# A change to a kernel

A Trainium2 kernel in raw Bass. Each change is traced through the code before it is run; then its result is given, and at the end why.

## The inputs

From the reference program:

~~~python
kernel_name = 'mk_gnn_ffn_d1_gnn_r8_6a3e82'
~~~

The reference program's inputs, by name, type and shape:

~~~text
x: float32 [6250, 256]
src: int32 [200000]
dst: int32 [200000]
edge_attr_16: float32 [200000, 16]
edge_attr_4: float32 [200000, 4]
L0_gnn_W_n: float32 [256, 256]
L0_gnn_attn_l: float32 [8, 32, 4]
L0_gnn_attn_r: float32 [8, 32, 4]
L0_gnn_attn_m: float32 [8, 16, 4]
L0_ffn_router_w: float32 [8, 256]
L0_ffn_w1: float32 [8, 682, 256]
L0_ffn_w2: float32 [8, 256, 682]
L0_ffn_w3: float32 [8, 682, 256]
~~~

## The kernel

This version passes the check below. Parts that the changes do not touch are left out, as marked.

~~~python
import concourse.bass as bass
from concourse import mybir
from contextlib import ExitStack
F32 = mybir.dt.float32
I32 = mybir.dt.int32
BF16 = mybir.dt.bfloat16
ALU = mybir.AluOpType
ACT = mybir.ActivationFunctionType
AX = mybir.AxisListType
ds = bass.ds
P = 128
NODES, DIM = 6250, 256
EDGES = 200000
HEADS, HDIM, T, F = 8, 32, 4, 16
# ... lines 15 to 22 left out
CHUNK = 100
CHUNKS = COLS // CHUNK
RC = 4 + T + F
G = 2
ITEM = G * P
QI = 4
QT = QI * G
NI = 16
BT = NI * G
QUADS = NI // QI
BATCHES = -(-((EDGES + BLOCKS * (ITEM - 1)) // ITEM + 1) // NI)
ITEMS = BATCHES * NI
PAD = 5 * 64
NO_NODE = 8192
BIG = 2.0 ** 100
PW = HEADS * (HDIM + 1)
FD = PW + HT
KC = DIM // P
HCH = -(-HID // P)
HLAST = HID - (HCH - 1) * P
HALF = HID // 2
W13 = 2 * HID
TILES = (2 * NODES + EXPERTS * (P - 1)) // P
SLOT_TILES = TILES + 2
ROUNDS = BATCHES // 2
PER_ROUND = 2 * (2 * QUADS + 10)
LAG = 18
FILL = -(-SLOT_TILES // (ROUNDS - 2))
assert ROUNDS * 2 == BATCHES and EP * COLS == EDGES and PAD >= ITEM + 1 and NI * HEADS == P
BC = 7
EARLY = 5
assert BLOCKS % BC == 0 and TILES % BC == 0
class Steps:
    def __init__(self, eng, sem):
        self.eng, self.sem, self.base, self.n = eng, sem, 0, 0
    def loop(self, i, per, first=0):
        assert self.per is None
        self.start, self.first, self.i, self.per, self.n = self.base, first, i, per, 0
    def end(self, rounds):
        assert self.n == self.per, (self.n, self.per)
        self.base, self.n, self.per = self.start + rounds * self.per, 0, None
    per = None
    def __call__(self, ins):
        ins.then_inc(self.sem, 1)
        self.n += 1
        if self.per is None:
            self.base += 1
            self.n = 0
            self.eng.wait_ge(self.sem, self.base)
        else:
            self.eng.wait_ge(self.sem, self.i * self.per + (self.start - self.first * self.per + self.n))
def wait_apart(eng, sem, value, tick):
    eng.wait_ge(sem, value)
    eng.sem_inc(tick, 1)
def flat(ap):
    return ap.rearrange("p a n -> p (a n)")
def join_stats(dve, step, stats, mv, tmp, var_ok):
    mean = [stats[:, :, 1], stats[:, :, 4]]
    dve.tensor_tensor(tmp[:, :, 0], mean[0], mean[1], ALU.subtract)
    dve.tensor_tensor(tmp[:, :, 1], stats[:, :, 2], stats[:, :, 5], ALU.add)
    step(dve.tensor_tensor(mv[:, :, 0], mean[0], mean[1], ALU.add))
    dve.tensor_scalar(mv[:, :, 0], mv[:, :, 0], 0.5, None, ALU.mult)
    step(dve.scalar_tensor_tensor(tmp[:, :, 0], tmp[:, :, 0], 0.25, tmp[:, :, 0], ALU.mult, ALU.mult))
    dve.scalar_tensor_tensor(mv[:, :, 1], tmp[:, :, 1], 1.0 / DIM, tmp[:, :, 0], ALU.mult, ALU.add).then_inc(var_ok, 1)
# ... lines 87 to 89 left out
def gnn_moe_kernel(nc, x, src, dst, edge16, edge4, w_n, attn_l, attn_r, attn_m, router_w, w1, w2, w3, out):
# ... lines 91 to 102 left out
    with ExitStack() as ctx:
# ... lines 104 to 113 left out
        def sb(stack, name, shape, dt=F32):
            return stack.enter_context(nc.sbuf_tensor(name, shape, dt))
        def ps(stack, name, shape):
            return stack.enter_context(nc.psum_tensor(name, shape, F32))
# ... lines 118 to 134 left out
        def take(n, count):
            at = [work[:, taken[0] + c * n:taken[0] + (c + 1) * n] for c in range(count)]
            taken[0] += n * count
            assert taken[0] <= (BLOCKS + 1) * PW
# ... lines 139 to 151 left out
        with ExitStack() as st:
# ... lines 153 to 168 left out
            ps_w = ps(st, "ps_w", [P, 512])
            ps_t = [ps(st, f"ps_t{i}", [P, 512]) for i in range(2)]
            ps_f = [ps(st, f"ps_f{i}", [P, 512]) for i in range(2)]
# ... lines 172 to 179 left out
            with nc.Block() as block:
                @block.gpsimd
                def _(pool):
# ... lines 183 to 203 left out
                def _(sp):
# ... lines 205 to 252 left out
                def _(act):
# ... lines 254 to 264 left out
                    act.copy(wn_t[:, 0, :], ps_w[:, 0:DIM])
                    act.copy(wn_t[:, 1, :], ps_w[:, DIM:2 * DIM]).then_inc(wt_sb, 1)
                    act.wait_ge(wlr_ps, 1)
                    for k in range(KC):
                        act.copy(wall[:, k, DIM:DIM + 2 * HT], ps_t[k][:, 0:2 * HT])
                    act.copy(rt[:, :, :], ps_f[0][:, 0:KC * EXPERTS].rearrange("p (k e) -> p k e", k=KC)).then_inc(wall_ok, 1)
                    act.wait_ge(var_ok, 1)
                    act.activation(rstd[:, :], mv[:, :, 1], ACT.Sqrt, bias=eps[:, 0:1]).then_inc(std_ok, 1)
                    def copy_xt(b, u):
                        act.wait_ge(xt_ps, b + 1)
                        act.copy(xt[:, u, :, :], ps_t[u][:, 0:KC * P].rearrange("p (k n) -> p k n", k=KC)).then_inc(xt_sb, 1)
# ... lines 276 to 278 left out
                    def pack(j, u):
# ... lines 280 to 284 left out
                        act.copy(to[:, :, 0], src_sb[0:EP, ds(c * CHUNK, CHUNK)])
                        act.copy(to[:, :, 1], dst_sb[0:EP, ds(c * CHUNK + 1, CHUNK)])
                        act.copy(to[:, :, 2], pen[0:EP, ds(c * CHUNK, CHUNK)])
                        act.copy(to[:, :, 4:4 + T], e4_st[u][0:EP, :].rearrange("p (t f) -> p t f", f=T))
                        act.copy(to[:, :, 4 + T:RC], e16_st[u][0:EP, :].rearrange("p (t f) -> p t f", f=F)).then_inc(rec_ok, 1)
# ... lines 290 to 309 left out
                def _(dve):
# ... lines 311 to 319 left out
                    dve.tensor_scalar(pen[:, :], pen[:, :], BIG, -BIG, ALU.mult, ALU.add).then_inc(pen_ok, 1)
                    def count(b):
                        dve.tensor_scalar(junk[:, :], dst_sb[:, 1:COLS + 1], thr[:, ds(b, 1)], 0.0, ALU.is_lt, ALU.add,
# ... lines 323 to 337 left out
                    def rows_out(b, u):
                        dve.wait_ge(f_ps, b + 1)
                        dve.tensor_copy(fo[:, u, 0:PW].rearrange("p (h d) -> p h d", h=HEADS)[:, :, 0:HDIM],
                                        ps_f[u][:, 0:DIM].rearrange("p (h d) -> p h d", h=HEADS))
                        dve.tensor_copy(fo[:, u, PW:FD], ps_f[u][:, DIM:DIM + HT])
# ... lines 343 to 364 left out
                def _(pe):
# ... lines 366 to 411 left out
        with ExitStack() as st:
# ... lines 413 to 426 left out
            ps_c = ps(st, "ps_c", [P, 512])
            ps_b = ps(st, "ps_b", [P, 1024])
            blk_f = sb(st, "blk_f", [1, ITEMS])
            ps_wt = [ps(st, f"ps_wt{i}", [P, 1024]) for i in range(2)]
# ... lines 431 to 444 left out
            with nc.Block() as block:
                @block.sync
                def _(sp):
# ... lines 448 to 465 left out
                def _(pool):
# ... lines 467 to 486 left out
                def _(dve):
# ... lines 488 to 492 left out
                    dve_steps(dve.tensor_scalar(passed[:, :], steps_k[0:BLOCKS, :], nblk[:, :], 0.0, ALU.is_lt, ALU.add,
                                                accum_out=nit[:, :]))
                    dve.scalar_tensor_tensor(dq[:, :], nit[:, :], -float(ITEM), nblk[:, :], ALU.mult, ALU.add).then_inc(nit_ok, 1)
# ... lines 496 to 504 left out
                    for g in range(2):
                        at = slice(g * HI, (g + 1) * HI)
                        dve_steps(dve.scalar_tensor_tensor(start_f[:, at], w_iota[0:1, at], float(ITEM), ps_b[0:1, g * 512:g * 512 + HI],
                                                           ALU.mult, ALU.add))
# ... lines 509 to 511 left out
                def _(pe):
# ... lines 513 to 526 left out
                    with pe.Fori(0, EXPERTS // 2) as i:
                        for u in range(2):
                            pe.wait_ge(wrow_in[u], i * 80 + 80)
                            for n, outs in enumerate(weight_turns(u)):
                                pe.wait_ge(turned_sb, i * (2 * TURNS) + (u * TURNS + n + 1))
                                tile = ps_wt[(u * TURNS + n) % 2]
                                for o, w, rows in outs:
                                    k = rows.shape[0]
                                    last = pe.transpose(tile[0:w, o:o + k], rows, ident[0:k, 0:k])
                                last.then_inc(turned, 1)
                @block.scalar
                def _(act):
                    act.sem_inc(turned_sb, 2)
                    with act.Fori(0, EXPERTS // 2) as i:
                        for u in range(2):
                            act.wait_ge(out_free[u], i + 1)
                            for n in range(TURNS):
                                act.wait_ge(turned, i * (2 * TURNS) + (2 * TURNS + u * TURNS + n + 1))
                                tile = ps_wt[(u * TURNS + n) % 2]
                                if n < 2 * KC:
                                    m, k = divmod(n, KC)
                                    last = act.copy(w13o[u][:, k, m * HID:(m + 1) * HID], tile[:, 0:HID])
                                else:
                                    c = 2 * (n - 2 * KC)
                                    if c + 1 < HCH - 1:
                                        last = act.copy(w2o[u][:, c:c + 2, :],
                                                        tile[:, :].rearrange("p (c d) -> p c d", c=2)[:, :, 0:DIM])
                                    else:
                                        act.copy(w2o[u][:, c, :], tile[:, 0:DIM])
                                        last = act.copy(w2o[u][0:HLAST, c + 1, :], tile[0:HLAST, 512:512 + DIM])
                                last.then_inc(turned_sb, 1)
        start_ctx.close()
        with ExitStack() as st:
            rows = [sb(st, f"rows{w}", [P, BT, FD]) for w in range(2)]
# ... lines 561 to 568 left out
            pen_t = sb(st, "pen_t", [P, ITEM + 1])
            e16 = [sb(st, f"e16_{w}", [P, BT, F]) for w in range(2)]
            mask = [sb(st, f"mask{w}", [P, BT, T]) for w in range(2)]
            e16_t = [sb(st, f"e16_t{u}", [P, P]) for u in range(2)]
            hot_t = [sb(st, f"hot_t{u}", [P, QT, P]) for u in range(2)]
            hot = [sb(st, f"hot{u}", [P, QT, P]) for u in range(2)]
            neg_rel = [sb(st, f"neg_rel{w}", [P, BT]) for w in range(2)]
            neg_part = sb(st, "neg_part", [P, 1])
            term = sb(st, "term", [P, QT, HT])
            summed = sb(st, "summed", [P, BT, HEADS])
            score = sb(st, "score", [P, G, NI, HEADS])
            weight = sb(st, "weight", [P, BT, HEADS])
            top_t = sb(st, "top_t", [P, ITEM])
            item_sel = sb(st, "item_sel", [P, NI])
            head_sel = sb(st, "head_sel", [P, P])
            head_sel_t = sb(st, "head_sel_t", [P, NI, HEADS])
            ends = sb(st, "ends", [P, 3, NI])
            head_pen = sb(st, "head_pen", [P, NI])
            whole = sb(st, "whole", [P, 1])
            whole_h = sb(st, "whole_h", [HEADS, NI])
            links = sb(st, "links", [P, 36])
            drop = sb(st, "drop", [P, 1])
            drop_d = sb(st, "drop_d", [P, HEADS])
            picked = sb(st, "picked", [P, 2, NI])
# ... lines 593 to 611 stand in the diff
                return ap.rearrange("q (p j) -> q j p", j=G)[:, j, :]
            def tile_of(u, j):
                return u * G + j
            (prep_ok, stored, prep_ps, rows_ok, idx_ok, taken_ok, rel_ok, first_ok, far_ok, item_made, e16_ps, e16_sb, term_ps, term_used, scored, xs_ps,
             ends_ok, ends_ps, linked, carry_ps, tops_ok, back_ps, less_max, p_ok, exp_ok, less_ok, scale_ok, rescaled, msg_ok, square_ok, hot_ok,
             acc_done, added, fills3, e3_const) = map(sem, (
                 "prep_ok", "stored", "prep_ps", "rows_ok", "idx_ok", "taken_ok", "rel_ok", "first_ok", "far_ok", "item_made", "e16_ps", "e16_sb", "term_ps",
                 "term_used", "scored", "xs_ps", "ends_ok", "ends_ps", "linked", "carry_ps", "tops_ok", "back_ps", "less_max", "p_ok", "exp_ok",
                 "less_ok", "scale_ok", "rescaled", "msg_ok", "square_ok", "hot_ok", "acc_done", "added", "fills3", "e3_const"))
            pen_ok = sem("pen_turned")
            rec_in, dst_row_in, pen_in = ([sem(f"{n}{w}") for w in range(2)] for n in ("rec_in", "dst_row_in", "pen_in"))
            gathered = [sem(f"gathered{q}") for q in range(2 * QUADS)]
            def after(eng, s, value):
                if not isinstance(value, int) or value > 0:
                    eng.wait_ge(s, value)
            def after_apart(eng, s, value):
                if not isinstance(value, int) or value > 0:
                    wait_apart(eng, s, value, tick)
            def batches(i, w, per, off=0):
                return i * (2 * per) + (w * per + off)
            def is_batch(i, w, off=0):
                return not isinstance(i, int) or 0 <= i * 2 + w + off < BATCHES
            def quad(w, v, off):
                at = w * QUADS + v + off
                return at, at % (2 * QUADS), at // (2 * QUADS)
            def is_quad(i, at):
                return not isinstance(i, int) or 0 <= i * (2 * QUADS) + at < BATCHES * QUADS
            def item(w, v, u, off):
                at = w * NI + v * QI + u + off
                return at, at % (2 * NI)
            def is_item(i, at):
                return not isinstance(i, int) or 0 <= i * (2 * NI) + at < ITEMS
# ... lines 644 to 657 left out
            with nc.Block() as block:
                @block.sync
                def _(sp):
                    def load_records(batch, w):
                        for u in range(NI):
                            k0 = sp.value_load(start_i[0:1, ds(batch * NI + u, 1)], min_val=0, max_val=EDGES)
                            sp.dma_start(of_item(rec[w], u).rearrange("p j c -> p (j c)"),
                                         rec_d[ds(k0, ITEM), :].rearrange("(p j) c -> p (j c)", j=G)).then_inc(rec_in[w], 16)
# ... lines 666 to 672 left out
                    def targets(i, w):
                        after_apart(sp, item_made, batches(i, w, QUADS, QUADS))
# ... lines 675 to 685 left out
                            penalties(i, w)
                        if is_batch(i, w, 2):
                            targets(i, w)
                    load_records(0, 0)
                    all_slots(slot, sp)
                    sp.wait_ge(rec_in[0], 16 * NI * (BATCHES // 2 + 1))
                @block.gpsimd
                def _(pool):
                    def slot(i, w):
                        if not is_batch(i, w):
                            return
                        wait_apart(pool, idx_ok, batches(i, w, 1, 1), tick)
                        for u in range(NI):
                            after_apart(pool, acc_done, batches(i, w, NI, u - 2 * NI + 1))
                            for j in range(G):
                                t = tile_of(u, j)
                                pool.indirect_dma_start(rows[w][:, t, :], None, table,
                                                        bass.IndirectOffsetOnAxis(ap=idx[w][:, t:t + 1], axis=0)).then_inc(
                                                            gathered[w * QUADS + u // QI], 16)
                    all_slots(slot, pool)
                @block.tensor
                def _(pe):
                    def turn_e16(i, at, s, r):
# ... lines 709 to 715 stand in the diff
                        pe.wait_ge(e16_sb, k1)
                        after(pe, term_used, k1 - 2)
                        pe.matmul(ps_term[s % 2][:, 0:QT * HT], e16_t[s % 2][:, :], bm[:, :, :].rearrange("p t d -> p (t d)"), start=True, stop=False)
                        pe.wait_ge(item_made, k1)
                    def right_terms(i, at, s, u):
                        b = pe.value_load(blk_i[0:1, ds(i * (2 * NI) + (at * QI + u), 1)], min_val=0, max_val=BLOCKS)
                        for j in range(G):
                            t = u * G + j
                            last = pe.matmul(ps_term[s % 2][:, t * HT:(t + 1) * HT], hot_t[s % 2][:, t, :], flat(er[:, ds(b, 1), :]),
                                             start=False, stop=(t == QT - 1))
                        if u == QI - 1:
                            last.then_inc(term_ps, 1)
                    def sums(i, at, m):
                        k1 = i * (2 * NI) + (at + 1)
                        if m % NI == 0:
# ... lines 731 to 739 stand in the diff
                        after(pe, less_max, batches(i, w, 1))
                        wait_apart(pe, scored, batches(i, w, 1, 1), tick)
                        for j in range(G):
                            last = pe.transpose(in_tile(x_at, j), score[:, j, :, :].rearrange("p i h -> p (i h)"), ident[:, :])
                        last.then_inc(xs_ps, 1)
                    def item_ends(i, w):
                        if is_batch(i, w, 2):
                            pe.wait_ge(rows_ok, batches(i, w, 1, 3))
                        wait_apart(pe, ends_ok, batches(i, w, 1, 1), tick)
                        pe.matmul(ends_at, head_sel[:, :], ends[:, :, :], start=True, stop=True).then_inc(ends_ps, 1)
                    def carries(i, w):
                        wait_apart(pe, linked, batches(i, w, 1, 1), tick)
                        pe.matmul(carry_at, head_sel_t[:, :, :].rearrange("p i h -> p (i h)"),
                                  links[:, :].rearrange("p (c i) -> p c i", c=2)[:, :, 0:NI], start=True, stop=True)
                        pe.matmul(drop_at, ones[:, :], drop_d[:, :], start=True, stop=True).then_inc(carry_ps, 1)
                    def back(i, w):
                        wait_apart(pe, tops_ok, batches(i, w, 1, 1), tick)
                        for j in range(G):
                            last = pe.transpose(back_at[:, j * P:(j + 1) * P], in_tile(top_t[:, :], j), ident[:, :])
                        last.then_inc(back_ps, 1)
                    def turn_prep(i, w):
                        after(pe, less_ok, batches(i, w, 1))
                        wait_apart(pe, prep_ok, batches(i, w, 1, 3), tick)
                        pe.transpose(prep_at, prep_f[w][:, :], ident[:, :]).then_inc(prep_ps, 1)
                    def slot(i, w):
                        for v in range(QUADS):
                            at1, s1, r1 = quad(w, v, 1)
                            at2, s2, r2 = quad(w, v, 2)
                            for u in range(QI):
                                if is_quad(i, at1):
                                    if u == 0:
                                        edge_terms(i, at1, s1)
                                    right_terms(i, at1, s1, u)
                                if u == 1 and is_quad(i, at2):
                                    turn_e16(i, at2, s2, r2)
                                at, m = item(w, v, u, -LAG)
                                if is_item(i, at):
                                    sums(i, at, m)
                                if v == 2 and u == 2 and is_batch(i, w, 2):
                                    turn_prep(i, w)
                                if v == QUADS - 1 and is_batch(i, w):
                                    (turn_scores, item_ends, carries, back)[u](i, w)
                    all_slots(slot, pe)
                @block.scalar
                def _(act):
                    def copy_e16(i, at, s):
# ... lines 786 to 792 stand in the diff
                        after(act, term_ps, k1 - 2)
                        act.activation(hot_t[s % 2][:, :, :], dst_row[s // QUADS][:, s % QUADS * QT:(s % QUADS + 1) * QT, :], ACT.Square,
                                       bias=neg_part[:, 0:1]).then_inc(far_ok, 1)
                    def mark(i, at, s):
                        k1 = i * (2 * QUADS) + (at + 1)
                        act.wait_ge(far_ok, k1)
                        act.activation(hot_t[s % 2][:, :, :], hot_t[s % 2][:, :, :], ACT.Relu, bias=1.0, scale=-1.0).then_inc(item_made, 1)
                    def squares(i, at, m):
                        k1 = i * (2 * NI) + (at + 1)
                        if m % NI == 0:
                            act.wait_ge(rel_ok, i * 2 + (at // NI + 1))
                        after(act, acc_done, k1 - 2 * QI)
                        for j in range(G):
                            t = tile_of(m % NI, j)
                            act.activation(hot[m // QI % 2][:, t % QT, :], iota_row[:, :], ACT.Square, bias=neg_rel[m // NI][:, t:t + 1]).then_inc(square_ok, 1)
                    def one_hot(i, at, s):
                        k1 = i * (2 * QUADS) + (at + 1)
                        act.wait_ge(square_ok, i * (2 * QUADS * QT) + (at + 1) * QT)
                        act.activation(hot[s % 2][:, :, :], hot[s % 2][:, :, :], ACT.Relu, bias=1.0, scale=-1.0).then_inc(hot_ok, 1)
                    def exp_batch(i, w):
                        after(act, msg_ok, batches(i, w, NI, -NI))
                        act.wait_ge(less_max, batches(i, w, 1))
                        act.activation(p_at, weight[:, :, :], ACT.Exp, scale=1.0 / 3.0).then_inc(p_ok, 1)
                        in_rows = rows[1 - w][:, :, 0:PW].rearrange("p e (h d) -> p e h d", h=HEADS)[:, :, :, HDIM]
                        act.activation(in_rows, weight[:, :, :], ACT.Exp, scale=1.0 / 3.0).then_inc(exp_ok, 1)
                    def scales(i, w):
                        act.wait_ge(less_ok, batches(i, w, 1))
                        after(act, rescaled, batches(i, w, 1, -1))
                        act.activation(scale[:, :], less[:, :], ACT.Exp, scale=1.0 / 3.0).then_inc(scale_ok, 1)
                    def turn_penalties(i, w):
                        act.wait_ge(pen_in[w], i * 16 + 16)
                        after(act, tops_ok, batches(i, w, 1))
                        act.copy(pen_t[:, 0:ITEM].rearrange("q (p j) -> q p j", j=G),
                                 pen_in_rows[:, :].rearrange("q (j p) -> q p j", j=G)).then_inc(pen_ok, 1)
                    def unpack(i, w):
                        act.wait_ge(rec_in[w], i * (16 * NI) + 32 * NI)
                        after(act, term_used, batches(i, w, QUADS, QUADS))
                        after(act, e16_ps, batches(i, w, QUADS, QUADS))
                        act.copy(mask[w][:, :, :], rec[w][:, :, RC - F - T:RC - F])
                        act.copy(e16[w][:, :, :], rec[w][:, :, RC - F:RC]).then_inc(taken_ok, 1)
                    def slot(i, w):
                        if w == 0 and not isinstance(i, int):
                            act.dma_start(slots_x[ds((i - 1) * (FILL * P), FILL * P), :].rearrange("(p j) d -> p j d", p=P),
                                          zero_row[:, :].unsqueeze(1).to_broadcast([P, FILL, DIM])).then_inc(fills3, 16)
                        for v in range(QUADS):
                            at2, s2, r2 = quad(w, v, 2)
                            at3, s3, _ = quad(w, v, -3)
                            for u in range(QI):
                                at, m = item(w, v, u, -3 * QI)
                                if is_item(i, at):
                                    squares(i, at, m)
                                if v == 0 and u == 1 and is_batch(i, w, -1):
                                    exp_batch(i, w)
                                if v == 0 and u == 2 and is_batch(i, w, -1):
                                    scales(i, w)
                                if v == 1 and u == 3 and is_batch(i, w):
                                    turn_penalties(i, w)
                                if u == 1 and is_quad(i, at2):
                                    copy_e16(i, at2, s2)
                                    compare(i, at2, s2, r2)
                                if u == 2 and is_quad(i, at2):
                                    mark(i, at2, s2)
                                if u == QI - 1 and is_quad(i, at3):
                                    one_hot(i, at3, s3)
                                if v == QUADS - 1 and u == 1 and is_batch(i, w, 2):
                                    unpack(i, w)
                    act.dma_start(slots_y[TILES * P:SLOT_TILES * P, :].rearrange("(p j) d -> p j d", p=P),
                                  zero_row[:, :].unsqueeze(1).to_broadcast([P, 2, DIM])).then_inc(fills3, 16)
                    act.wait_ge(e3_const, 1)
                    all_slots(slot, act)
                    act.wait_ge(fills3, 16 * (ROUNDS - 2 + 1))
                @block.vector
                def _(dve):
                    step = dve_steps
                    dve.tensor_scalar(neg_part[:, :], part[:, :], -1.0, None, ALU.mult).then_inc(e3_const, 1)
                    for w in range(2):
# ... lines 869 to 873 left out
                    step(dve.tensor_reduce(head_sel[:, 0:HEADS], heads_of, AX.X, ALU.add))
                    step(dve.tensor_reduce(item_sel[:, :], items_of, AX.X, ALU.add))
# ... lines 876 to 882 left out
                    def prepare(i, w):
                        dve.wait_ge(rec_in[w], i * (16 * NI) + 32 * NI)
                        after(dve, prep_ps, batches(i, w, 1, 1))
                        of_items = base[:, ds(batches(i, w, NI, 2 * NI), NI)]
                        dve.tensor_tensor(prep_f[w][:, 0:BT].rearrange("p (i j) -> p i j", j=G), rec[w][:, :, 1].rearrange("p (i j) -> p i j", j=G),
                                          of_items.unsqueeze(2).to_broadcast([P, NI, G]), ALU.subtract)
                        dve.tensor_copy(prep_f[w][:, BT:2 * BT], rec[w][:, :, 2]).then_inc(prep_ok, 1)
                    def take_prep(i, w):
                        dve.wait_ge(prep_ps, batches(i, w, 1, 3))
                        after(dve, stored, batches(i, w, 32, 64))
                        dve.tensor_scalar(rel_b[:, :], prep_at[0:BT, :], float(P), None, ALU.min)
                        dve.tensor_copy(pen_s[BT:2 * BT, :], prep_at[BT:2 * BT, :]).then_inc(rows_ok, 1)
                    def take_idx(i, w):
                        dve.tensor_copy(idx[w][:, :], rec[w][:, :, 0]).then_inc(idx_ok, 1)
                    def relate(i, w):
                        after(dve, hot_ok, batches(i, w, QUADS, -QUADS))
# ... lines 899 to 903 left out
                    def left_and_right(i, w, v):
                        k1, s = i * (2 * QUADS) + (w * QUADS + v + 1), w * QUADS + v
                        dve.wait_ge(term_ps, k1)
                        dve.wait_ge(gathered[s], i * (16 * QT) + 16 * QT)
                        z = ps_term[s % 2][:, 0:QT * HT].rearrange("p (t d) -> p t d", t=QT)
                        step(dve.tensor_tensor(z, z, rows[w][:, v * QT:(v + 1) * QT, PW:FD], ALU.add))
                        dve.tensor_tensor(term[:, :, :].rearrange("p t (h d) -> p t h d", h=HEADS), z.rearrange("p t (h d) -> p t h d", h=HEADS),
                                          mask[w][:, v * QT:(v + 1) * QT, :].unsqueeze(2).to_broadcast([P, QT, HEADS, T]), ALU.mult).then_inc(term_used, 1)
                        dve.wait_ge(term_used, k1)
                        step(dve.tensor_reduce(summed[:, v * QT:(v + 1) * QT, :],
                                               term[:, :, :].rearrange("p t (h d) -> p t h d", h=HEADS), AX.X, ALU.add))
                    def scores(i, w):
                        for j in range(G):
                            s2 = summed[:, :, :].rearrange("p (i j) h -> p j i h", j=G)[:, j, :, :]
# ... lines 918 to 924 left out
                    def item_tops(i, w):
                        dve.wait_ge(xs_ps, batches(i, w, 1, 1))
                        step(dve.tensor_tensor_scan(x_at, pen_t[:, 0:ITEM], x_at, -BIG, ALU.add, ALU.max))
                        step(dve.tensor_tensor_scan(top_t[:, ::-1], pen_t[:, 1:ITEM + 1][:, ::-1], x_at[:, ::-1], -BIG, ALU.add, ALU.max))
                        dve.tensor_scalar(ends[:, 0, :], item_sel[:, :], x_at[:, ITEM - 1:ITEM], None, ALU.mult)
                        dve.scalar_tensor_tensor(ends[:, 1, :], item_sel[:, :], top_t[:, 0:1], head_pen[:, :], ALU.mult, ALU.add).then_inc(ends_ok, 1)
                    def link(i, w):
                        dve.wait_ge(ends_ps, batches(i, w, 1, 1))
                        at = ends_at[0:HEADS, :, :]
                        dve.tensor_copy(whole_h[:, :], at[:, 2, :])
                        step(dve.tensor_copy(links[0:HEADS, 0:1], links[0:HEADS, NI:NI + 1]))
                        dve.tensor_tensor_scan(links[0:HEADS, 1:NI + 1], whole_h[:, :], at[:, 0, :], links[0:HEADS, 0:1], ALU.add, ALU.max)
                        step(dve.tensor_tensor_scan(links[0:HEADS, 17:17 + NI][:, ::-1], whole_h[:, ::-1], at[:, 1, :][:, ::-1], -BIG, ALU.add, ALU.max))
                        step(dve.tensor_scalar(drop[0:HEADS, :], links[0:HEADS, 0:1], links[0:HEADS, 17:18], 0.0, ALU.subtract, ALU.min))
                        dve.tensor_scalar(drop_d[:, :], ident[:, 0:HEADS], drop[:, :], None, ALU.mult).then_inc(linked, 1)
                    def tops(i, w):
                        dve.wait_ge(carry_ps, batches(i, w, 1, 1))
                        step(dve.tensor_tensor(picked[:, :, :], carry_at, item_sel[:, :].unsqueeze(1).to_broadcast([P, 2, NI]), ALU.mult))
                        step(dve.tensor_reduce(carry[:, :], picked[:, :, :], AX.X, ALU.add))
                        step(dve.tensor_tensor_scan(x_at, pen_t[:, 0:ITEM], x_at, carry[:, 0:1], ALU.add, ALU.max))
                        dve.tensor_tensor_scan(top_t[:, ::-1], pen_t[:, 1:ITEM + 1][:, ::-1], x_at[:, ::-1], carry[:, 1:2],
                                               ALU.add, ALU.max).then_inc(tops_ok, 1)
                        dve.wait_ge(first_ok, batches(i, w, 1, 1))
                        after(dve, scale_ok, batches(i, w, 1))
                        dve.tensor_scalar(less[:, :], drop_at, first[:, :], None, ALU.mult).then_inc(less_ok, 1)
                    def below_top(i, w):
                        dve.wait_ge(back_ps, batches(i, w, 1))
                        after(dve, exp_ok, batches(i, w, 1, -1))
                        dve.tensor_tensor(weight[:, :, :].rearrange("p (i j) h -> p j i h", j=G), score[:, :, :, :],
                                          back_at.rearrange("p (j i h) -> p j i h", j=G, h=HEADS), ALU.subtract).then_inc(less_max, 1)
                    def weigh(i, at, m):
                        if m % NI == 0:
                            dve.wait_ge(p_ok, i * 2 + (at // NI + 1))
                        r = of_item(rows[m // NI], m % NI)[:, :, 0:PW].rearrange("p j (h d) -> p j h d", h=HEADS)[:, :, :, 0:HDIM]
                        p4 = of_item(p_at, m % NI).unsqueeze(3).to_broadcast([P, G, HEADS, HDIM])
                        dve.tensor_tensor(r, r, p4, ALU.mult).then_inc(msg_ok, 1)
                    def add(i, at, m):
                        k1 = i * (2 * NI) + (at + 1)
                        b = dve.value_load(blk_i[0:1, ds(i * (2 * NI) + at, 1)], min_val=0, max_val=BLOCKS)
                        so_far = acc[:, ds(b, 1), :, :].rearrange("p a h d -> p (a h) d")
                        after(dve, added, k1 - 1)
                        if m % NI == 0:
                            n1 = i * 2 + (at // NI + 1)
                            dve.wait_ge(scale_ok, n1)
# ... lines 969 to 975 stand in the diff
                                at, m = item(w, v, u, -LAG)
                                if is_item(i, at):
                                    weigh(i, at, m)
                                at, m = item(w, v, u, -LAG - 2)
                                if is_item(i, at):
                                    add(i, at, m)
                                if u == 0 and is_batch(i, w):
                                    left_and_right(i, w, v)
                                if v == 0:
                                    if u == 0 and is_batch(i, w):
                                        relate(i, w)
                                    if u == 0 and is_batch(i, w, -1):
                                        below_top(i, w)
                                    if u == 2 and is_batch(i, w):
                                        first_node(i, w)
                                if v == 2:
                                    if u == 1 and is_batch(i, w, 2):
                                        prepare(i, w)
                                    if u == 2 and is_batch(i, w):
                                        whole_items(i, w)
                                    if u == 3 and is_batch(i, w, 2):
                                        take_prep(i, w)
                                if v == QUADS - 1 and u == 0 and is_batch(i, w, 2):
                                    take_idx(i, w)
                                if v == QUADS - 1 and is_batch(i, w):
                                    if u == 0:
                                        scores(i, w)
                                    else:
                                        (item_tops, link, tops)[u - 1](i, w)
                    all_slots(slot, dve, step)
        edges_ctx.close()
        w13 = sb(ctx, "w13", [P, EXPERTS, KC * W13])
        gates = sb(ctx, "gates", [P, 2, BLOCKS])
# ... lines 1009 to 1012 left out
        with ExitStack() as st:
# ... lines 1014 to 1019 left out
            ps_t = [ps(st, f"ps_t2{i}", [P, 512]) for i in range(2)]
            ps_l = [ps(st, f"ps_l{i}", [P, 512]) for i in range(2)]
# ... lines 1022 to 1024 left out
            with nc.Block() as block:
                @block.vector
                def _(dve):
# ... lines 1028 to 1032 left out
                    with dve.Fori(0, BLOCKS // BC) as c:
# ... lines 1034 to 1039 left out
                        step(dve.tensor_tensor(x4, x4, rows4, ALU.add))
# ... lines 1041 to 1062 left out
                def _(sp):
# ... lines 1064 to 1073 left out
                def _(act):
                    act.wait_ge(var_ok, 1)
                    act.activation(rstd2[:, :], mv2[:, :, 1], ACT.Sqrt, bias=eps[:, 0:1]).then_inc(std_ok, 1)
                    def copy_xt(b, u):
                        act.wait_ge(xt_ps, b + 1)
                        act.copy(xt[:, u, :, :], ps_t[u][:, 0:KC * P].rearrange("p (k n) -> p k n", k=KC)).then_inc(xt_sb, 1)
                    def copy_logits(b, u):
                        act.wait_ge(l_ps, b + 1)
                        act.copy(flat(lg[:, ds(b, 1), :]), ps_l[u][:, 0:EXPERTS]).then_inc(l_sb, 1)
# ... lines 1083 to 1093 left out
                def _(pe):
# ... lines 1095 to 1099 left out
                    def logits(b, u):
                        pe.wait_ge(xt_sb, b + 1)
                        for k in range(KC):
                            last = pe.matmul(ps_l[u][:, 0:EXPERTS], xt[:, u, k, :], rt[:, k, :], start=(k == 0), stop=(k == KC - 1))
# ... lines 1104 to 1121 left out
        with ExitStack() as st:
# ... lines 1123 to 1142 left out
            ps_before = ps(st, "ps_before", [P, 512])
            ps_total = ps(st, "ps_total", [P, 512])
# ... lines 1145 to 1149 left out
            with nc.Block() as block:
                @block.gpsimd
                def _(pool):
# ... lines 1153 to 1171 left out
                def _(sp):
# ... lines 1173 to 1176 left out
                def _(act):
# ... lines 1178 to 1180 left out
                def _(pe):
# ... lines 1182 to 1186 left out
                def _(dve):
# ... lines 1188 to 1192 left out
                    step(dve.tensor_reduce(den[:, :], prob[:, :, :], AX.X, ALU.add))
# ... lines 1194 to 1202 left out
                    step(dve.scalar_tensor_tensor(prob[:, :, :], pick1[:, :, :], -2.0, prob[:, :, :], ALU.mult, ALU.add))
                    pick(1, pick2)
                    step(dve.scalar_tensor_tensor(den[:, :], best[:, 0, :], 1e-9, best[:, 1, :], ALU.add, ALU.add))
# ... lines 1206 to 1209 left out
                    for n in range(2):
                        step(dve.tensor_scalar(spare[:, n, :], real[:, :], -1.0, 1.0, ALU.mult, ALU.add))
                        step(dve.tensor_scalar(den[:, 0:1], part[:, :], float((TILES + n) * P), None, ALU.add))
                        step(dve.tensor_scalar(spare[:, n, :], spare[:, n, :], den[:, 0:1], None, ALU.mult))
                    step(dve.tensor_tensor(hit[:, :, :], pick1[:, :, :], pick2[:, :, :], ALU.add))
# ... lines 1215 to 1218 left out
                    for e in range(EXPERTS):
                        step(dve.tensor_tensor_scan(seen[:, e, :], before[:, e, :], total[:, e, :], 0.0, ALU.mult, ALU.add))
                    step(dve.tensor_tensor(before[:, :, :], seen[:, :, :], total[:, :, :], ALU.subtract))
                    step(dve.tensor_scalar(tiles_i[:, :], seen[:, :, BLOCKS - 1], float(P - 1), None, ALU.add))
# ... lines 1223 to 1225 left out
                    step(dve.tensor_tensor_scan(tend[:, :], tbase[:, :], tiles[:, :], 0.0, ALU.mult, ALU.add))
                    step(dve.tensor_tensor(tbase[:, :], tend[:, :], tiles[:, :], ALU.subtract))
                    step(dve.scalar_tensor_tensor(slot[:, :, :], tbase[:, :].unsqueeze(1).to_broadcast(wide), float(P),
                                                  ps_before[:, 0:BLOCKS * EXPERTS].rearrange("p (b e) -> p b e", e=EXPERTS),
                                                  ALU.mult, ALU.add))
                    step(dve.tensor_tensor(slot[:, :, :], slot[:, :, :], before[:, :, :].rearrange("p e b -> p b e"), ALU.add))
                    for n, choice in enumerate((pick1, pick2)):
                        step(dve.tensor_tensor(choice[:, :, :], choice[:, :, :], slot[:, :, :], ALU.mult))
                        step(dve.tensor_reduce(slots_f[:, n, :], choice[:, :, :], AX.X, ALU.add))
                        step(dve.tensor_tensor(slots_f[:, n, :], slots_f[:, n, :], real[:, :], ALU.mult))
                        step(dve.tensor_tensor(slots_f[:, n, :], slots_f[:, n, :], spare[:, n, :], ALU.add))
# ... lines 1237 to 1239 left out
                    step(dve.tensor_reduce(texp[:, :], past[:, :, :], AX.X, ALU.add))
# ... lines 1241 to 1257 left out
        with ExitStack() as st:
            w2s = sb(st, "w2s", [P, EXPERTS, HCH * DIM])
            w2s_in = sem("w2s_in")
            ps_h = [ps(st, f"ps_h{n}", [P, 512]) for n in range(4)]
            ps_g = ps(st, "ps_g", [P, 1024])
            ps_t = ps(st, "ps_t3", [P, 512])
            ps_y = ps(st, "ps_y3", [P, 512])
# ... lines 1265 to 1268 left out
            def after(eng, s, value):
                if not isinstance(value, int) or value > 0:
                    eng.wait_ge(s, value)
# ... lines 1272 to 1282 left out
            with nc.Block() as block:
                @block.sync
                def _(sp):
                    def load(i, v):
                        after(sp, xt_ps, (i - 1) * UT + v + 1)
# ... lines 1288 to 1297 left out
                def _(pool):
# ... lines 1299 to 1305 left out
                def _(act):
                    def copy_xt(i, v):
                        act.wait_ge(xt_ps, i * UT + (v + 1))
                        act.copy(xt[v], ps_t[:, 0:KC * P]).then_inc(xt_sb, 1)
                    def finish(i, v):
# ... lines 1311 to 1313 left out
                        act.copy(ht[v][:, 0:HCUT * P], ps_g[:, 0:HCUT * P]).then_inc(ht_a, 1)
                        return lambda: (act.wait_ge(y_ps, k + 1), after(act, y_out[v], i * 16),
                                        act.copy(yo[v], ps_y[:, 0:DIM]).then_inc(y_sb, 1))
                    def tile(i, v):
                        k = i * UT + v
                        act.wait_ge(h1_ps, k + 1)
                        after(act, ht_ps, k - UT + 1)
# ... lines 1321 to 1334 left out
                def _(dve):
# ... lines 1336 to 1355 left out
                def _(pe):
# ... lines 1357 to 1381 left out
                    def tile(i, v):
# ... lines 1383 to 1387 left out
                        after(pe, silu_ok, k)
                        up(e, v, 0, h1_ps)
                        u = (v - 1) % UT
                        if not first_tile:
                            pe.wait_ge(h_ok, k)
                            after(pe, ht_a, k - 1)
                            after(pe, ht_d, k - 1)
# ... lines 1395 to 1398 left out
                        if not first_tile:
# ... lines 1400 to 1402 left out
                            after(pe, y_sb, k - 1)
# ... lines 1404 to 1423 left out
        with ExitStack() as st:
# ... lines 1425 to 1434 left out
            with nc.Block() as block:
                @block.gpsimd
                def _(pool):
                    def fetch(i, v, b):
                        after(pool, mix2, b - UB + 1)
# ... lines 1440 to 1446 left out
                def _(sp):
# ... lines 1448 to 1453 left out
                def _(dve):
                    def mix(i, v, b):
                        dve.wait_ge(y_in[v], i * 32 + 32)
                        dve.wait_ge(x_in3[v], i * 16 + 16)
                        dve.scalar_tensor_tensor(xo[v], ya[v], flat(gates[:, 0:1, ds(b, 1)]), xo[v], ALU.mult, ALU.add).then_inc(mix1, 1)
                        dve.wait_ge(mix1, b + 1)
                        dve.scalar_tensor_tensor(xo[v], yb[v], flat(gates[:, 1:2, ds(b, 1)]), xo[v], ALU.mult, ALU.add).then_inc(mix2, 1)
                    in_turn(dve, mix)
                @block.scalar
                def _(act):
# ... lines 1464 to 1490 left out
~~~

## The check

Each version is built for the chip and then run in the instruction-level simulator with its race detector on. The run must end, and the outputs must be finite and agree with the reference within bounds. A version can fail by a data race, a semaphore race, a deadlock, NaN or inf, wrong values, a read of memory that it has not written, or a refusal by the build. The simulator fills memory that was never written with NaN and refuses most reads of bytes that still belong to an earlier tile.

## Change 1, to the kernel above

~~~diff
--- before.py
+++ after.py
@@ -593,19 +593,18 @@
             carry = sb(st, "carry", [P, 2])
             less = sb(st, "less", [P, HEADS])
             scale = sb(st, "scale", [P, HEADS])
-            ps_e16 = ps(st, "ps_e16", [P, 512])
             ps_p = ps(st, "ps_p", [P, 512])
             ps_term = [ps(st, f"ps_term{u}", [P, 512]) for u in range(2)]
-            ps_acc = [ps(st, f"ps_acc{u}", [P, 512]) for u in range(2)]
+            ps_acc = [ps(st, f"ps_acc{u}", [P, 512]) for u in range(QI)]
             ps_x = ps(st, "ps_x", [P, 512])
-            ps_l = ps(st, "ps_l", [P, 512])
             x_at = ps_x[:, 0:ITEM]
             back_at = ps_x[:, ITEM:2 * ITEM]
             p_at = ps_p[:, 0:BT * HEADS].rearrange("p (e h) -> p e h", h=HEADS)
-            ends_at = ps_l[:, 0:3 * NI].rearrange("p (c i) -> p c i", i=NI)
-            carry_at = ps_l[:, 64:64 + 2 * NI].rearrange("p (c i) -> p c i", i=NI)
-            drop_at = ps_l[:, 96:96 + HEADS]
-            prep_at = ps_l[:, P:2 * P]
+            ends_at = ps_p[:, 256:256 + 3 * NI].rearrange("p (c i) -> p c i", i=NI)
+            carry_at = ps_p[:, 320:320 + 2 * NI].rearrange("p (c i) -> p c i", i=NI)
+            drop_at = ps_p[:, 352:352 + HEADS]
+            prep_at = ps_acc[0][:, 3 * P:4 * P]
+            e16_at = ps_acc[1][:, 3 * P:4 * P]
             def of_item(ap, u):
                 return ap[:, u * G:(u + 1) * G, :]
             def in_tile(ap, j):
@@ -709,7 +708,7 @@
                         k1 = i * (2 * QUADS) + (at + 1)
                         pe.wait_ge(taken_ok, (i + r) * 2 + (s // QUADS + 1))
                         after(pe, e16_sb, k1 - 1)
-                        pe.transpose(ps_e16[:, 0:P], e16[s // QUADS][:, s % QUADS * QT:(s % QUADS + 1) * QT, :].rearrange("p t f -> p (t f)"),
+                        pe.transpose(e16_at, e16[s // QUADS][:, s % QUADS * QT:(s % QUADS + 1) * QT, :].rearrange("p t f -> p (t f)"),
                                      ident[:, :]).then_inc(e16_ps, 1)
                     def edge_terms(i, at, s):
                         k1 = i * (2 * QUADS) + (at + 1)
@@ -731,9 +730,9 @@
                             pe.wait_ge(exp_ok, i * 2 + (at // NI + 1))
                         pe.wait_ge(msg_ok, k1)
                         pe.wait_ge(hot_ok, i * (2 * QUADS) + (at // QI + 1))
-                        after(pe, added, k1 - 2)
+                        after(pe, added, k1 - QI)
                         for j in range(G):
-                            last = pe.matmul(ps_acc[m % 2][:, 0:PW], hot[m // QI % 2][:, m % QI * G + j, :], rows[m // NI][:, tile_of(m % NI, j), 0:PW],
+                            last = pe.matmul(ps_acc[m % QI][:, 0:PW], hot[m // QI % 2][:, m % QI * G + j, :], rows[m // NI][:, tile_of(m % NI, j), 0:PW],
                                              start=(j == 0), stop=(j == G - 1))
                         last.then_inc(acc_done, 1)
                     def turn_scores(i, w):
@@ -786,7 +785,7 @@
                         k1 = i * (2 * QUADS) + (at + 1)
                         act.wait_ge(e16_ps, k1)
                         after(act, term_ps, k1 - 2)
-                        act.copy(e16_t[s % 2][:, :], ps_e16[:, 0:P]).then_inc(e16_sb, 1)
+                        act.copy(e16_t[s % 2][:, :], e16_at).then_inc(e16_sb, 1)
                     def compare(i, at, s, r):
                         k1 = i * (2 * QUADS) + (at + 1)
                         act.wait_ge(dst_row_in[s // QUADS], (i + r) * 16 + 16)
@@ -969,7 +968,7 @@
                             dve.tensor_tensor(so_far, so_far, scale[:, :].unsqueeze(2).to_broadcast([P, HEADS, HDIM + 1]), ALU.mult).then_inc(rescaled, 1)
                             dve.wait_ge(rescaled, n1)
                         dve.wait_ge(acc_done, k1)
-                        dve.tensor_tensor(so_far, so_far, ps_acc[m % 2][:, 0:PW].rearrange("p (h d) -> p h d", h=HEADS), ALU.add).then_inc(added, 1)
+                        dve.tensor_tensor(so_far, so_far, ps_acc[m % QI][:, 0:PW].rearrange("p (h d) -> p h d", h=HEADS), ALU.add).then_inc(added, 1)
                     def slot(i, w):
                         for v in range(QUADS):
                             for u in range(QI):
~~~

### Trace

1. Hunks in order.
 - PSUM list: `ps_e16` and `ps_l` go. `ps_acc` grows from 2 to `QI` = 4 tensors. `ends_at`, `carry_at` and `drop_at` move to `ps_p` columns 256:304, 320:352 and 352:360. `prep_at` moves to `ps_acc[0]` columns 384:512, and `e16_at` is `ps_acc[1]` columns 384:512.
 - `turn_e16` (PE) writes `e16_at`.
 - `sums` (PE) waits `added` at `k1 - QI` and writes `ps_acc[m % QI]`.
 - `copy_e16` (ACT) reads `e16_at`.
 - `add` (DVE) reads `ps_acc[m % QI]`.

2. Space and columns. The banks were 1+1+2+2+1+1 = 8 and are now 1 (`ps_p`) + 2 (`ps_term`) + 4 (`ps_acc`) + 1 (`ps_x`) = 8, each [P, 512] fp32, one 2 KiB bank. `p_at` is BT*HEADS = 32*8 = 256 columns. `PW` = 8*33 = 264, which is below 384. No columns overlap, and each matmul output stays inside one bank. All new operands are PE writes or ACT/DVE reads of fp32 PSUM, which is legal.

3. Is the ring of four accumulators right? Item `at` uses bank `m % 4`, and m is `at` mod 32, so 32 wraps evenly. Item 4 has k1 = 5 and waits `added >= 1`, so item 0 has been added before bank 0 is rewritten. Item 5 waits for 2. In a middle trip, item 37 waits for 34, which covers item 33, the previous user of bank 1. `add` waits `acc_done >= k1`. The ring itself closes.

4. Do `first_mm` clears hurt data? The Trainium skill's PSUM page states that `first_mm` clears bits over the whole bank, not data. The two `sums` matmuls (j = 0, 1) are adjacent in PE program order, so no transpose falls between them. `carries` and `item_ends` are one-matmul groups. Stored numbers in other columns remain, so this gives no wrong value.

5. Bank sharing is the next matter. The PSUM page says that TensorE writing and VectorE or ScalarE accessing one bank × quadrant at once collide even at disjoint columns, and that guarding must be by bank. All operands here span 128 partitions, except that some reads cover fewer, so the quadrants overlap. The question for each bank is whether its engines are ordered.

6. `ps_p` has these accesses: ACT writes `p_at` in `exp_batch`; DVE reads `p_at` in every `weigh`; PE writes `ends_at` in `item_ends` and `carry_at`, `drop_at` in `carries`; DVE reads those. Take the second batch, i = 0, w = 1. At v = 3, u = 1 the step number is n = 16+12+1 = 29. DVE runs `weigh` of item 11, `add` of item 9, then `item_tops`, whose last instruction raises `ends_ok` to 2. At n = 30 DVE next issues `weigh` of item 12: `m % NI` is 12, so no `p_ok` wait precedes it. It reads `p4 = of_item(p_at, 12)` from `ps_p`.

7. PE at n = 29 reaches `item_ends`: `rows_ok` at 4 if `is_batch(i, w, 2)`, then `wait_apart(pe, ends_ok, 2)`, then `pe.matmul(ends_at, ...)` into `ps_p`. Does anything order this matmul against `weigh` of item 12? DVE waits for `ends_ps` only inside `link`, which comes after `weigh(12)` and `add(10)` at u = 2. `add(10)` waits `acc_done >= 11`, which is `sums(10)` at PE step 28, before `item_ends`, so it gives no order either. On the PE side, `msg_ok` for item 12 is awaited in `sums(12)` at n = 30, after `item_ends`. Neither side waits for the other. Both are released by the same moment, the end of `item_tops`: PE starts its write on `ends_ok`, and DVE goes directly on to the read. The two touch the same bank on all four quadrants.

8. The same holds one step later. `link` raises `linked`; PE runs `carries` into `ps_p`, while DVE at u = 3 issues `weigh` of item 13 before `tops` reaches `dve.wait_ge(carry_ps, ...)`. The pattern recurs in each later batch. In the first batch items 14-18 and 15-18 are negative, so it does not arise there. Before the change these PE writes went to `ps_l`, whose other accesses were guarded: `item_ends` waits `rows_ok` for the disjoint `prep_at`, and `turn_prep` waits `less_ok` for `drop_at`.

9. `ps_acc[1]` for `turn_e16`: at n with u = 1, for example n = 29, PE transposes into bank 1 before `sums(11)`. DVE `add` of item 9 reads bank 1 and waits only `acc_done >= 10`, reached at PE step 27. PE has by then awaited `msg_ok` for item 10 and `added >= 7`, neither of which covers `add(9)`. The `e16_sb` wait is ACT's copy for the preceding quad. This pair too is unordered.

10. ACT's `copy_e16` reads `ps_acc[1]` at step 29 after `e16_ps`. PE's `sums(13)` at n = 31 writes bank 1; the wait on that copy's `e16_sb` stands in `edge_terms` at n = 32, later. `hot_ok` for item 13 comes from a `one_hot` that ACT issues at n = 27, before the copy. `sums(13)` and the copy are unordered.

11. `ps_acc[0]` for `turn_prep`: at n = 26 (v = 2, u = 2), PE has just run `sums(8)` into bank 0 and then transposes `prep_at` into the same bank. DVE `add(8)` waits only `acc_done >= 9`, raised by `sums(8)`. `turn_prep` waits `less_ok` from an earlier batch and `prep_ok`, which DVE raises at n = 25 before `add(8)` at n = 28. Nothing holds `add(8)` behind the transpose except DVE's own `take_prep` at n = 27, which waits `prep_ps`; DVE program order puts it before `add(8)` at 28. This place closes where `prep` runs.

12. Deadlock? The added dependency is only the looser `k1 - QI` wait, and no wait was tightened. Semaphore increments are unchanged, so no new cycle or semaphore race is seen.

13. Weighing: numbers, ring and space hold. The moved `ends_at` and `carry_at` put PE writes in the bank that DVE reads in `weigh`, with no order and near-simultaneous release. `e16_at` adds at least two more unordered pairs. The forecast is a PSUM bank conflict, reported as a data race.

Verdict before the run: it fails with a data race (chance of passing: 6 in 100).

### Result

The version failed with a data race.

~~~text
PsumBankConflict: PSUM bank conflict (core 0): PE WRITE(ps_acc1) and the earlier Activation READ(ps_acc1) both use PSUM bank 4, partitions 0-31, and nothing orders them: the earlier instruction is Activation instruction #266 and engine PE is only synchronized with Activation instructions through #265.
Prior Instruction I-6679 : ACT TensorCopy wait:S[term_ps]>=5 out=[dt.float32@e16_t0_set:[[128, 128], [1, 128]]] in=[dt.float32@ps_acc1_set+384:[[512, 128], [1, 128]]]  update:S[e16_sb]++1
Current Instruction I-4388 :  PE Matmult wait:S[hot_ok]>=1 out=[dt.float32@ps_acc1_set:[[512, 128], [1, 264]]] in=[dt.float32@rows0_set+592:[[9472, 128], [1, 264]], dt.float32@hot0_set+256:[[1024, 128], [1, 128]]] start_tensor_calc=True stop_tensor_calc=False tile_size=(128, 128) tile_position=(0, 0) 
~~~

## Trying a fix

Step 10 found it: Activation I-6679, #266, is the copy from `ps_acc1`; PE I-4388, synchronized through #265, is `sums(1)`. A repair gives `e16_at` the guarded `ps_term` banks, closing step 9 too; reading weights from `rows` clears `ps_p` for steps 7 and 8.

~~~diff
--- before.py
+++ after.py
@@ -600,10 +600,9 @@
             x_at = ps_x[:, 0:ITEM]
             back_at = ps_x[:, ITEM:2 * ITEM]
-            p_at = ps_p[:, 0:BT * HEADS].rearrange("p (e h) -> p e h", h=HEADS)
             ends_at = ps_p[:, 256:256 + 3 * NI].rearrange("p (c i) -> p c i", i=NI)
             carry_at = ps_p[:, 320:320 + 2 * NI].rearrange("p (c i) -> p c i", i=NI)
             drop_at = ps_p[:, 352:352 + HEADS]
             prep_at = ps_acc[0][:, 3 * P:4 * P]
-            e16_at = ps_acc[1][:, 3 * P:4 * P]
+            e16_at = [t[:, 3 * P:4 * P] for t in ps_term]
             def of_item(ap, u):
                 return ap[:, u * G:(u + 1) * G, :]
@@ -709,5 +708,6 @@
                         pe.wait_ge(taken_ok, (i + r) * 2 + (s // QUADS + 1))
                         after(pe, e16_sb, k1 - 1)
-                        pe.transpose(e16_at, e16[s // QUADS][:, s % QUADS * QT:(s % QUADS + 1) * QT, :].rearrange("p t f -> p (t f)"),
+                        after(pe, term_used, k1 - 2)
+                        pe.transpose(e16_at[s % 2], e16[s // QUADS][:, s % QUADS * QT:(s % QUADS + 1) * QT, :].rearrange("p t f -> p (t f)"),
                                      ident[:, :]).then_inc(e16_ps, 1)
                     def edge_terms(i, at, s):
@@ -786,5 +786,5 @@
                         act.wait_ge(e16_ps, k1)
                         after(act, term_ps, k1 - 2)
-                        act.copy(e16_t[s % 2][:, :], e16_at).then_inc(e16_sb, 1)
+                        act.copy(e16_t[s % 2][:, :], e16_at[s % 2]).then_inc(e16_sb, 1)
                     def compare(i, at, s, r):
                         k1 = i * (2 * QUADS) + (at + 1)
@@ -812,5 +812,4 @@
                         after(act, msg_ok, batches(i, w, NI, -NI))
                         act.wait_ge(less_max, batches(i, w, 1))
-                        act.activation(p_at, weight[:, :, :], ACT.Exp, scale=1.0 / 3.0).then_inc(p_ok, 1)
                         in_rows = rows[1 - w][:, :, 0:PW].rearrange("p e (h d) -> p e h d", h=HEADS)[:, :, :, HDIM]
                         act.activation(in_rows, weight[:, :, :], ACT.Exp, scale=1.0 / 3.0).then_inc(exp_ok, 1)
@@ -954,7 +953,8 @@
                     def weigh(i, at, m):
                         if m % NI == 0:
-                            dve.wait_ge(p_ok, i * 2 + (at // NI + 1))
-                        r = of_item(rows[m // NI], m % NI)[:, :, 0:PW].rearrange("p j (h d) -> p j h d", h=HEADS)[:, :, :, 0:HDIM]
-                        p4 = of_item(p_at, m % NI).unsqueeze(3).to_broadcast([P, G, HEADS, HDIM])
+                            dve.wait_ge(exp_ok, i * 2 + (at // NI + 1))
+                        both = of_item(rows[m // NI], m % NI)[:, :, 0:PW].rearrange("p j (h d) -> p j h d", h=HEADS)
+                        r = both[:, :, :, 0:HDIM]
+                        p4 = both[:, :, :, HDIM].unsqueeze(3).to_broadcast([P, G, HEADS, HDIM])
                         dve.tensor_tensor(r, r, p4, ALU.mult).then_inc(msg_ok, 1)
                     def add(i, at, m):
~~~

`turn_e16` now follows the last DVE use of its bank, and `edge_terms` already waits for the ACT copy. `weigh` reads, after `exp_ok`, the same exponentials from `rows`, so `ps_p` keeps only the handshakes of `ends_at`, `carry_at` and `drop_at`. Four accumulators and eight banks remain. The new `term_used` wait points to an earlier DVE step, so a deadlock is unlikely; a left-out use of `p_at` or a hidden `prep_at` conflict is the remaining risk. Chance of passing: 87 in 100.

The patched version passed the check.

The run confirms that the patched version passes in the simulator; it was not run on a chip. The patch cures the fault and keeps four accumulators in eight banks. It adds one wait, of `turn_e16` for `term_used` at `k1 - 2`; `weigh` now waits for `exp_ok` where it waited for `p_ok`, and the activation that wrote `p_at` is gone. The `weigh` hunk was not tested alone, so no run shows that the `ps_p` pairs had to be mended.

## Why change 1 failed

The Trainium skill's PSUM page states that TensorE writing and ScalarE reading one bank × quadrant at once collide, even at disjoint columns, so a guard has to cover the bank × quadrant. The page reports an error and wrong reads, so on a chip the copy could read wrong data when the two overlap (not run).

Before the change, e16 had `ps_e16` to itself, and its next writer waited `after(pe, e16_sb, k1 - 1)`. The sums had no need of that wait.

The trace in hindsight. The forecast was right. Step 10 decided it: it names the reported pair and places the `e16_sb` wait too late. Its instance, item 13 at step 31 against the copy at step 29, is sound; the run met the same pattern earlier, with item 1 and quad 6. Step 13 put the `ps_p` pairs of steps 7 and 8 first; the run stopped elsewhere, so those and step 9 were never reported. The patched version has none of them: e16 lies in `ps_term`, and `p_at` has left `ps_p`. It leaves `prep_at` in `ps_acc[0]`, which agrees with step 11, and it passed.

To carry over. When a PSUM region moves into a bank that another stream uses, check every cross-engine pair that shares a quadrant of that bank, disjoint columns included, for a wait or a chain of waits that orders the earlier access before the later one; a wait protecting the old buffer's next writer may come too late for the new neighbour.
